# A change to a kernel

A Trainium2 kernel in raw Bass. Each change is traced through the code before it is run; then its result is given, and at the end why.

## The inputs

From the reference program:

~~~python
kernel_name = 'mk_gnn_resnorm_d4_gnn_r32_a80f78'
~~~

The reference program's inputs, by name, type and shape:

~~~text
x: float32 [3125, 128]
src: int32 [100000]
dst: int32 [100000]
edge_attr_64: float32 [100000, 64]
edge_weight: float32 [100000]
node_type_100: int32 [3125]
L0_gnn_Ws: float32 [5, 128, 128]
L0_gnn_bs: float32 [5, 128]
L1_gnn_W1: float32 [128, 128]
L1_gnn_as1: float32 [4, 32]
L1_gnn_ad1: float32 [4, 32]
L1_gnn_b1: float32 [128]
L1_gnn_W2: float32 [128, 128]
L1_gnn_as2: float32 [4, 32]
L1_gnn_ad2: float32 [4, 32]
L1_gnn_b2: float32 [128]
L1_gnn_W3: float32 [128, 128]
L1_gnn_as3: float32 [1, 128]
L1_gnn_ad3: float32 [1, 128]
L1_gnn_b3: float32 [128]
L2_gnn_emb: float32 [100, 128]
L2_gnn_Wd: float32 [64, 128]
L2_gnn_bd: float32 [128]
L2_gnn_Wc: float32 [256, 128]
L2_gnn_bc: float32 [128]
L3_gnn_W1: float32 [128, 128]
L3_gnn_b1: float32 [128]
L3_gnn_W2: float32 [128, 128]
L3_gnn_b2: float32 [128]
~~~

## The kernel

This version passes the check below. Parts that the changes do not touch are left out, as marked.

~~~python
from contextlib import ExitStack
import numpy as np
import concourse.bass as bass
from concourse import mybir
P = 128
N, E, D = 3125, 100000, 128
NB = -(-N // P)
NP_ = NB * P
T = 784
EP = P * T
SLOTS = 4
CT = 14
CT0 = 7
NRBF = 64
SKIP = 1 << 20
BIG = 3.0e38
GB = 3
NG = -(-NB // GB)
# ... lines 19 to 21 left out
WD = 32
# ... lines 23 to 33 left out
GR = 512
NLIST = -(-NB // 2)
NGR = EP // GR + NLIST - 1
SEG = NGR // NLIST
NPOS = NGR * GR
SRC = 2 * P
LO = 2 * P
NHI = NPOS // LO
# ... lines 42 to 55 left out
assert all((EP * i + NLIST * i * (GR - 1)) // (NLIST * GR) <= SEG * i for i in range(1, NLIST + 1))
CSCALE = 2.0 ** 40
NDEN = -(-NP_ // 512)
SZ = CT * (D + 2 * HEADS)
# ... lines 60 to 63 left out
for k, ps in enumerate(PASSES):
# ... lines 65 to 69 left out
GAT1, GAT2, GAT3, CF, GCN1, GCN2 = 5, 6, 7, 8, 9, 10
NDENSE = 11
POST = [range(0, 4), range(4, 7), range(7, NG)]
# ... lines 73 to 79 stand in the diff
        def sb(name, shape, dt=fp32):
            return ctx.enter_context(nc.sbuf_tensor(name, shape, dt))
        def sem(name):
            return ctx.enter_context(nc.semaphore(name))
        def dram(name, shape, dt=fp32):
            return nc.dram_tensor(name, shape, dt, kind="Internal").ap()
        table = {w: dram(f"table{w}", (NP_, w)) for w in (2 * D, D + 2 * HEADS)}
        runs = {w: dram(f"runs{w}", (EP, w)) for w in (D, D + 2 * HEADS)}
        adj = dram("adj", (NP_, NP_))
        runs_cf = dram("runs_cf", (EP, D))
# ... lines 90 to 96 stand in the diff
        dst_f, keep01, keepM, gate = (edges[:, q * T:(q + 1) * T] for q in range(4))
        src_i = edges[:, 4 * T:].bitcast(i32)
        idx = [sb(f"idx{b}", [P, CT], i32) for b in range(SLOTS)]
        GS = sb("GS", [P, 2 * SLOTS * SZ])
        G_all = GS[:, 0:SLOTS * SZ]
        G = [G_all[:, b * SZ:(b + 1) * SZ] for b in range(SLOTS)]
        S_all = GS[:, SLOTS * SZ:]
        S = [S_all[:, b * SZ:(b + 1) * SZ] for b in range(SLOTS)]
# ... lines 105 to 107 left out
        Hx = sb("Hx", [P, NB * (D + 8)])
        dst_i = Hx[:, 0:T].bitcast(i32)
        xT = sb("xT", [P, NP_])
        aggT = sb("aggT", [P, NP_])
        AGG = aggT[:, :].rearrange("p (b d) -> p b d", d=D)
        EMB = R[:, 0:NB * D].rearrange("p (b d) -> p b d", d=D)
        ad_e = sb("ad_e", [P, 4, NP_ // 4])
        ident = sb("ident", [P, P])
# ... lines 116 to 120 left out
        w_raw = aggT[:, 3 * T:3 * T + NL0 * D].rearrange("p (l d) -> p l d", d=D)
# ... lines 122 to 128 left out
        aux = sb("aux", [P, 2 * CT0 * P + SLOTS * CT0 * NRBF])
        eaT_all = aux[:, 0:2 * CT0 * P]
        eaT = eaT_all[0:NRBF + 1, :].rearrange("p (h n) -> p h n", h=2)
        ea_all = aux[:, 2 * CT0 * P:]
# ... lines 133 to 141 left out
        key_hot = [Hx[:, t * (KEYS // 2):(t + 1) * (KEYS // 2)].bitcast(bf16) for t in range(GE)]
# ... lines 143 to 147 left out
        counts = aggT[:, :]
        stairs = GS[:, 4 * GE * P + 2 * GE * NSLOT:4 * GE * P + 2 * GE * NSLOT + 3 * NSLOT]
        steps = stairs[:, 2 * NSLOT:3 * NSLOT]
        rows_a = [GS[:, q * GE * P:(q + 1) * GE * P] for q in range(4)]
        item_t = [GS[:, 4 * GE * P + q * GE * NSLOT:4 * GE * P + (q + 1) * GE * NSLOT] for q in range(2)]
        H0 = T * NLIST
        T1 = 200
        place_flat = GS[:, 2 * SLOTS * SZ - H0:]
        place_sb = place_flat.rearrange("p (t s) -> p t s", s=NLIST)
        assert 2 * SLOTS * SZ - H0 >= 2 * SZ and 2 * SLOTS * SZ - H0 + T1 * NLIST >= SLOTS * SZ
        hsplit = GS[:, H0:H0 + NLIST * HW // 2].bitcast(bf16)
        hsplit4 = hsplit.rearrange("p (b q d) -> p b q d", q=SPLIT, d=D)
# ... lines 160 to 166 stand in the diff
        V_sb = [xT[:, 512 + b * GR:512 + (b + 1) * GR] for b in range(4)]
        best = [R[:, 0:NB * D], ad_flat[:, 0:NB * D]]
        end_idx = Hx[:, GE * KEYS // 2:GE * KEYS // 2 + NLIST * NB].bitcast(i32)
        grp_list = Hx[0:1, GE * KEYS // 2 + NLIST * NB:GE * KEYS // 2 + NLIST * NB + NGR].bitcast(i32)
        l_of, src1, dst1, ldst = (ad_flat[:, q * T:(q + 1) * T] for q in range(4))
        l_eq, l_pos, l_prev, l_last = (xT[:, q * T:(q + 1) * T] for q in range(4))
        pos_hi, pos_val, pos_at = (aggT[:, q * T:(q + 1) * T] for q in range(3))
        pos_act = aggT[:, T:3 * T].rearrange("p (q t) -> p q t", t=T)
        lists = X[:, :, :].rearrange("p b d -> p (b d)")[:, 2400:3200]
        kept = aggT[:, 3 * T + NL0 * D:3 * T + NL0 * D + 208]
# ... lines 177 to 182 left out
        hi_hot = [[ring[:, t * (NHI // 2):(t + 1) * (NHI // 2)].bitcast(fp16) for t in range(CT0)] for ring in (xflat, R)]
        lo_hot_s = [[ring[:, CT0 * NHI // 2 + t * (LO // 2):CT0 * NHI // 2 + (t + 1) * (LO // 2)].bitcast(fp16) for t in range(CT0)] for ring in (xflat, R)]
        lo_far = [xflat[:, 2400 + q * LO:2400 + (q + 1) * LO] for q in range(2)]
        sort_col = [R[:, 2400 + q * 2 * CT0:2400 + (q + 1) * 2 * CT0].rearrange("p (q t) -> p q t", t=CT0) for q in range(2)]
# ... lines 187 to 193 stand in the diff
        dst_row = [S_all[:, j * NP_:(j + 1) * NP_] for j in range(2)]
        pos_exp = [R[:, 0:NP_], xT[:, :]]
# ... lines 196 to 201 stand in the diff
        nodes = sb("nodes", [P, 16, NB])
        nodes_i = sb("nodes_i", [P, 3, NB], i32)
        edge_i = sb("edge_i", [P, 5], i32)
# ... lines 205 to 225 left out
        tmpg = GS[:, 2 * NP_ + 8 * NB * 4:2 * NP_ + 8 * NB * 4 + GB * D].rearrange("p (b d) -> p b d", d=D)
        tmp_h = [GS[:, 8192 + q * GB * D:8192 + (q + 1) * GB * D].rearrange("p (b d) -> p b d", d=D) for q in range(2)]
# ... lines 228 to 230 left out
        na = GS[:, 2 * NP_:2 * NP_ + 8 * NB * 4].rearrange("p (q n) -> p q n", q=8)
        PS = ctx.enter_context(nc.psum_tensor("PS", [P, 8, 512], fp32))
# ... lines 233 to 266 left out
        aggT_ps = sem("aggT_ps")
        aggT_sb = sem("aggT_sb")
# ... lines 269 to 295 left out
        cf_in = sem("cf_in")
        cf_ready = sem("cf_ready")
# ... lines 298 to 308 left out
        sort_ready = sem("sort_ready")
# ... lines 310 to 338 left out
        rows_ps = sem("rows_ps")
        rows_sb = sem("rows_sb")
        pair_exp = sem("pair_exp")
# ... lines 342 to 347 stand in the diff
        acc_T = sem("acc_T")
        acc_used = sem("acc_used")
        den_ps = sem("den_ps")
# ... lines 351 to 360 left out
        def blocks(g):
            return range(GB * g, min(NB, GB * g + GB))
        def span(g):
            return slice(blocks(g)[0], blocks(g)[-1] + 1)
# ... lines 365 to 372 left out
        def ps_rows(bank, g, w):
            return PS[:, bank, 0:w * len(blocks(g))].rearrange("p (b w) -> p b w", w=w)
        def psum_row():
            return PS[:, 0:7, :].rearrange("p k c -> p (k c)")[:, 0:NP_]
# ... lines 377 to 390 left out
        def adj_tile(q):
            slot = adj_slot(q)[0]
            return (G_all, S_all)[slot // 2][:, (slot % 2) * NP_:(slot % 2 + 1) * NP_]
# ... lines 394 to 404 left out
        def _(sp):
# ... lines 406 to 412 left out
            with nc.allow_non_contiguous_dma(reason="small vector, once"):
# ... lines 414 to 416 left out
            with nc.allow_non_contiguous_dma(reason="small vectors, once"):
# ... lines 418 to 443 left out
            def store_table(k, rw):
                for g in range(NG):
                    sp.wait_ge(h_sb, NG * k + g + 1)
                    sp.dma_start(node_rows(table[rw])[:, span(g), 0:WIDTH[k]], rows(Hx, WIDTH[k])[:, span(g), :]).then_inc(table_stored, 16)
# ... lines 448 to 458 left out
            def groups_io(z):
                def bring(q):
# ... lines 461 to 465 left out
                    sp.dma_start(keep8[:, at], srt_keep[g0 * GR:(g0 + 4) * GR].rearrange("(o e) -> o e", o=1).to_broadcast([P, 4 * GR])).then_inc(quad_in[h], 16)
                    if z == 0:
                        sp.dma_start(src8[:, at], srt_src[g0 * GR:(g0 + 4) * GR].rearrange("(o e) -> o e", o=1).to_broadcast([P, 4 * GR])).then_inc(quad_in[h], 16)
                    else:
                        sp.dma_start(hot8[:, 4 * h:4 * h + 4, :], hot_rows[g0:g0 + 4, :, :].rearrange("g p e -> p g e")).then_inc(quad_in[h], 16)
                def store_rows(i):
                    sp.wait_ge(group_sb, z * NGR + i + 1)
                    sp.dma_start(vrow[P + i * GR:P + (i + 1) * GR, :].rearrange("(p j) f -> p (j f)", j=4), T_sb[i % 4]).then_inc(row_stored[i % 4], 16)
                if z == 0:
                    sp.wait_ge(sort_ready, 1)
                    sp.dma_start(srt_src.rearrange("(p e) -> p e", p=QH), src_out).then_inc(sort_stored, 16)
                    sp.dma_start(srt_keep.rearrange("(p e) -> p e", p=QH), keep_out).then_inc(sort_stored, 16)
# ... lines 478 to 532 left out
            for g in range(NG):
                sp.wait_ge(end_in[g], 16 * len(blocks(g)) * NPASS)
            sp.wait_ge(item_stored, 16 * NSLOT)
            for q in range(4 * NB):
# ... lines 537 to 540 left out
                elif NB + 2 <= q < 2 * NB:
                    sp.wait_ge(pair_w, q - NB - 1)
                elif 2 * NB <= q < 2 * NB + SLOTS:
                    sp.wait_ge(pair_w, NB)
# ... lines 545 to 547 left out
            for g in range(NG):
# ... lines 549 to 551 left out
                if full:
                    sp.dma_start(out[a:a + full * P, :].rearrange("(b p) d -> p b d", p=P), X[:, blocks(g)[0]:blocks(g)[0] + full, :]).then_inc(out_stored, 16)
                    n_out += 1
                if n % P:
                    sp.dma_start(out[a + full * P:a + n, :], X[0:n % P, blocks(g)[0] + full, :]).then_inc(out_stored, 16)
# ... lines 557 to 559 left out
        def _(gp):
            count = 0
            def link(ins):
                nonlocal count
                count += 1
                ins.then_inc(chain_g, 1)
                gp.wait_ge(chain_g, count)
# ... lines 567 to 621 left out
            for k, ps in enumerate(PASSES):
# ... lines 623 to 629 left out
                if H:
                    gp.wait_ge(zero_stored, 32)
                    hv = rows(Hx, rw)
                    for b in range(NB):
                        if b % GB == 0:
                            gp.wait_ge(h_sb, NG * k + b // GB + 1)
# ... lines 636 to 689 left out
        def _(act):
# ... lines 691 to 697 left out
            def transposed(dst, ps_sem, sb_sem, g, n0):
                m = P * len(blocks(g))
                act.wait_ge(ps_sem, n0 + g + 1)
                if g == 0 and sb_sem is xT_sb and n0:
                    act.wait_ge(h_ps, n0)
                nc.scalar.copy(dst[:, GB * P * g:GB * P * g + m], PS[:, g % 2, 0:m]).then_inc(sb_sem, 1)
# ... lines 704 to 732 left out
            def item_keys(k, c):
# ... lines 734 to 739 left out
                for t in range(GE + 1):
                    if t < GE:
                        nc.scalar.activation(key_act[t], iota_n, ACT.Abs, bias=key_col[:, t:t + 1], scale=-1.0).then_inc(key_step, 1)
                    if t:
                        act.wait_ge(key_step, step + 1 + t)
                        nc.scalar.activation(key_act[t - 1], key_act[t - 1], ACT.Relu, bias=small[:, 31:32], scale=-CSCALE).then_inc(key_ready, 1)
# ... lines 746 to 765 left out
            def sort_lows(c, b):
# ... lines 767 to 772 left out
                for t in range(CT0 + 1):
                    if t < CT0:
# ... lines 775 to 778 left out
                        nc.scalar.activation(lo_far[t % 2], iota_n[:, 0:LO], ACT.Abs, bias=sort_col[q][:, 1, t:t + 1], scale=sort_col[q][:, 0, t:t + 1]).then_inc(key_step, 1)
# ... lines 780 to 786 left out
            for k, ps in enumerate(PASSES):
# ... lines 788 to 842 left out
                if kind == "gat":
# ... lines 844 to 849 left out
                    for q, groups in enumerate(POST):
                        act.wait_ge(post_arg, len(POST) * (k - GAT1) + q + 1)
                        cs = slice(span(groups[0]).start * H, span(groups[-1]).stop * H)
                        nc.scalar.activation(na[:, 4:6, cs], na[:, 2:4, cs], ACT.Exp).then_inc(post_exp, 1)
                        for g in groups:
                            layer_function(ACT.Relu, k, g)
# ... lines 856 to 863 stand in the diff
            act.wait_ge(rows_sb, 2)
            hx = rows(Hx, WIDTH[GAT3])
            for m in range(NB):
                if m >= 2:
# ... lines 868 to 873 stand in the diff
            act.wait_ge(pair_max, NB)
            nc.scalar.copy(den_rows, PS[0:NDEN, 7, :])
            nc.scalar.copy(xT[:, :], psum_row()).then_inc(acc_sb, 1)
# ... lines 877 to 890 left out
        def _(pe):
            pe.wait_ge(ready_const, 1)
            pe.wait_ge(part_ready, 1)
            nc.tensor.matmul(PS[:, 5, 0:P], small[:, 1:2].to_broadcast([P, P]), ident[:, :], start=True, stop=True)
            nc.tensor.matmul(PS[:, 5, P:P + 1], shift[:, :], small[:, 1:2], start=True, stop=True).then_inc(part_rows, 1)
            pe.wait_ge(part_ready, 2)
            nc.tensor.matmul(PS[:, 5, 2 * P:3 * P], small[:, 8:9].to_broadcast([P, P]), ident[:, :], start=True, stop=True).then_inc(part_rows, 1)
# ... lines 898 to 904 left out
            def dense(d):
                src, w = src_of(d), WIDTH[d]
                for g in range(NG):
# ... lines 908 to 911 left out
                    for n, b in enumerate(blocks(g)):
                        ins = nc.tensor.transpose(PS[:, g % 2, n * P:(n + 1) * P], src[:, b, :], ident[:, :])
# ... lines 914 to 917 left out
            def product(d, g):
# ... lines 919 to 922 left out
                for n, b in enumerate(blocks(g)):
                    o = PS[:, 2 + (NG * d + g) % 2, n * w:(n + 1) * w]
                    ins = nc.tensor.matmul(o, xT[:, b * P:(b + 1) * P], WR[:, d, 0:w], start=True, stop=(d != CF))
                    if d == CF:
                        ins = nc.tensor.matmul(o, aggT[:, b * P:(b + 1) * P], WR[:, NDENSE, 0:w], start=False, stop=True)
                ins.then_inc(h_ps, 1)
            weight(nc.tensor.transpose(PS[:, 4, 0:D], w_raw[:, 0, :], ident[:, :]))
            dense(0)
            for l in range(1, NL0):
                weight(nc.tensor.transpose(PS[:, 4, 0:D], w_raw[:, l, :], ident[:, :]))
            pe.wait_ge(att_ready, 1)
            for j, h in enumerate((HEADS, HEADS, 1)):
                weight(nc.tensor.transpose(PS[:, 4, 0:D], WR[:, GAT1 + j, 0:D], ident[:, :]))
# ... lines 936 to 939 left out
            for q in range(WPB):
                last_dst = WD * q + WD - 1
                ins = nc.tensor.matmul(PS[:, 5, q * NB:(q + 1) * NB], ident[:, last_dst:last_dst + 1].to_broadcast([P, P]), nd(N_CNT),
# ... lines 943 to 945 left out
            nc.tensor.matmul(PS[:, 7, 0:NLIST], small[:, 30:31].to_broadcast([P, P]), lists[:, 0:NLIST], start=True, stop=True)
            nc.tensor.matmul(PS[:, 7, 16:16 + NLIST], tri[:, :], lists[:, 0:NLIST], start=True, stop=True)
            nc.tensor.transpose(PS[0:NLIST, 7, 32:32 + P], lists[:, 16:16 + NLIST], ident[:, :]).then_inc(lists_ps, 1)
            pe.wait_ge(lists_step, LISTS_LAST)
            nc.tensor.transpose(PS[:, 7, 160:160 + NLIST], lists[0:NLIST, 200:200 + P], ident[0:NLIST, 0:NLIST]).then_inc(lists_ps, 1)
            pe.wait_ge(item_step, ITEMS_CHOSEN)
            nc.tensor.transpose(PS[0:NW - 1, 5, 0:P], win[:, 0, 0:NW - 1], ident[:, :]).then_inc(hi_ps, 1)
            pe.wait_ge(lists_step, LISTS_PLACED)
            pe.wait_ge(hi_taken, 1)
            def group_gather(z, i):
# ... lines 956 to 963 left out
                for m in range(2):
                    for q in range(SPLIT):
                        ins = nc.tensor.matmul(PS[:, i % 4, :], h_stage[i % 4][:, (m * SPLIT + q) * D:(m * SPLIT + q + 1) * D],
                                               hot[i % 8][:, m * GR:(m + 1) * GR],
# ... lines 968 to 1003 left out
            for k, ps in enumerate(PASSES):
# ... lines 1005 to 1013 left out
                if kind == "first":
                    pe.wait_ge(h_sb, NG)
                    def filters(i, first=False):
                        for b in range(SLOTS):
# ... lines 1018 to 1022 left out
                            for t in range(CT0):
                                ins = nc.tensor.transpose(PS[0:NRBF, t // 4, (t % 4) * P:(t % 4 + 1) * P],
                                                          ea[b][:, t * NRBF:(t + 1) * NRBF], ident[:, :])
# ... lines 1026 to 1035 left out
                    def sort_chunk(c, b, first=False, last=False):
                        for t in range(CT0):
                            pe.wait_ge(sort_hot, c * CT0 + t + 1)
                            pe.wait_ge(key_ready, c * CT0 + t + 1)
                            for j in range(2):
                                ins = nc.tensor.matmul(PS[:, 6 + j, 0:NHI], lo_hot_s[b % 2][t][:, j * P:(j + 1) * P], hi_hot[b % 2][t],
                                                       start=(first and t == 0), stop=(last and t == CT0 - 1), skip_group_check=True)
# ... lines 1043 to 1052 left out
                    sort_chunk(T // CT0 - 1, SLOTS - 1, last=True)
# ... lines 1054 to 1068 left out
                last = s_rows(SLOTS - 1, ps)[:, ps["CT"] - 1, :]
                ins = nc.tensor.transpose(PS[:, tail_bank(ps), 0:P], last[:, 0:D], ident[:, :])
                if kind == "first":
                    ins = nc.tensor.transpose(PS[:, 5, P:2 * P], s_cf(SLOTS - 1)[:, CT0 - 1, :], ident[:, :])
                if H:
                    nc.tensor.transpose(PS[0:H, 6, P:2 * P], last[:, D:D + H], ident[:, :])
                    ins = nc.tensor.transpose(PS[0:H, 6, 2 * P:3 * P], last[:, D + H:D + 2 * H], ident[:, :])
# ... lines 1076 to 1080 left out
                if kind == "first":
                    pe.wait_ge(sort_sb, 1)
                    for j in range(2):
                        for q in range(4):
                            c = (q % 2) * LO + j * P
                            ins = nc.tensor.transpose(PS[0:QH, 6 + q // 2, c:c + P],
                                                      sorted_sb[:, j * NHI:(j + 1) * NHI].rearrange("p (h q) -> p q h", q=4)[:, q, :], ident[:, :])
                    ins.then_inc(sort_T, 1)
                pe.wait_ge(tail_V, nth + 1)
                ins = nc.tensor.transpose(PS[:, tail_bank(ps), 0:P], V[:, 0:P], ident[:, :])
                if kind == "first":
                    ins = nc.tensor.transpose(PS[:, 5, P:2 * P], V2[:, 0:P], ident[:, :])
                if H:
                    nc.tensor.transpose(PS[:, 6, P:P + H], dV[0:H, 0:P], ident[0:H, 0:H])
                    ins = nc.tensor.transpose(PS[:, 6, 2 * P:2 * P + H], mV[0:H, 0:P], ident[0:H, 0:H])
                ins.then_inc(tail_C, 1)
                if kind == "first":
                    pe.wait_ge(item_step, ITEMS_FLOAT)
                    for q in range(2):
                        for t in range(GE):
                            for half, m in ((0, P), (1, NSLOT - P)):
                                c = t % 2 * NSLOT + half * P
                                nc.tensor.transpose(PS[:, 4 * q + t // 2, c:c + m],
                                                    rows_a[2 * q + half][0:m, t * P:(t + 1) * P], ident[0:m, 0:m])
                    nc.tensor.matmul(PS[:, 3, NSLOT:2 * NSLOT], small[0:NW - 1, 30:31].to_broadcast([NW - 1, P]), steps[0:NW - 1, :], start=True, stop=True).then_inc(item_ps, 1)
                    pe.wait_ge(item_step, ITEMS_TAKEN)
            dense(GAT3)
            pe.wait_ge(dense_step, DENSE_MIN)
# ... lines 1109 to 1122 stand in the diff
                    pe.wait_ge(max_used, g - 1)
                for n, b in enumerate(blocks(g)):
                    ins = nc.tensor.transpose(PS[:, g % 2, n * P:(n + 1) * P], big_max[:, b * P:(b + 1) * P], ident[:, :])
                ins.then_inc(max_T, 1)
            pe.wait_ge(dense_step, DENSE_ROWS)
            for j, q in enumerate((N_ROW1, N_ROW2)):
                if j:
                    pe.wait_ge(rows_sb, 1)
                for b in range(NB):
                    ins = nc.tensor.matmul(PS[:, b // 4, (b % 4) * P:(b % 4 + 1) * P], nodes[:, q, b:b + 1].to_broadcast([P, P]),
# ... lines 1133 to 1150 stand in the diff
            ins.then_inc(den_ps, 1)
            for g in range(NG):
                if g >= 2:
                    pe.wait_ge(acc_used, g - 1)
                for n, b in enumerate(blocks(g)):
                    ins = nc.tensor.transpose(PS[:, g % 2, n * P:(n + 1) * P], xT[:, b * P:(b + 1) * P], ident[:, :])
# ... lines 1157 to 1159 left out
            for r in range(2):
# ... lines 1161 to 1163 left out
                for m in range(NB):
                    q = (2 + r) * NB + m
                    adj_wait(pe, q)
                    for c in range(0, NP_, 512):
                        n = min(512, NP_ - c)
                        ins = nc.tensor.matmul(PS[:, c // 512, 0:n], rows(Hx, D)[:, m, :], adj_tile(q)[:, c:c + n],
# ... lines 1170 to 1174 left out
                for g in range(NG):
                    if g >= 2:
                        pe.wait_ge(gcn_out, r * NG + g - 1)
                    for n, b in enumerate(blocks(g)):
                        ins = nc.tensor.transpose(PS[:, g % 2, n * P:(n + 1) * P], xT[:, b * P:(b + 1) * P], ident[:, :])
# ... lines 1180 to 1182 left out
        def _(dve):
            vec = nc.vector
            count = 0
            def link(ins):
                nonlocal count
                count += 1
                ins.then_inc(chain_v, 1)
                dve.wait_ge(chain_v, count)
            def tt(o, a, b, op):
                return vec.tensor_tensor(o, a, b, op)
            def ts(o, a, s1, s2, op0, op1=None):
                return vec.tensor_scalar(o, a, s1, s2, op0, op1) if op1 is not None else vec.tensor_scalar(o, a, s1, None, op0)
            link(vec.memset(ad_e[:, :, :], 0.0))
            link(vec.memset(FX2[:, :], -BIG))
# ... lines 1197 to 1199 left out
            link(vec.memset(small[:, 30:31], 1.0))
            link(vec.memset(small[:, 31:32], CSCALE))
            link(vec.memset(keep_run[:, :], -BIG))
# ... lines 1203 to 1205 left out
            link(vec.memset(mV[:, 0:1], -BIG))
# ... lines 1207 to 1211 left out
            link(ts(small[:, 1:2], dst_f[:, T - 1:T], 1.0, None, ALU.add))
            ts(small[:, 2:3], dst_f[:, 0:1], 1.0, None, ALU.add).then_inc(part_ready, 1)
# ... lines 1214 to 1216 left out
            link(ts(keepM[:, :], keepM[:, :], BIG, None, ALU.mult))
# ... lines 1218 to 1220 left out
            link(vec.tensor_copy(small[:, 3:4], PS[:, 5, P:P + 1]))
            link(ts(nd(N_T0), nval[:, :], 1.0, None, ALU.add))
# ... lines 1223 to 1225 left out
            link(ts(nd(N_P), nd(N_P), float(P - 1), None, ALU.min))
            vec.tensor_copy(nodes_i[:, 2, :], nd(N_P)).then_inc(p_ready, 1)
            link(tt(small[:, 4:5], small[:, 2:3], small[:, 3:4], ALU.is_equal))
            link(tt(small[:, 5:6], small[:, 1:2], small[:, 2:3], ALU.is_equal))
            tt(small[:, 8:9], small[:, 4:5], small[:, 5:6], ALU.mult).then_inc(part_ready, 1)
            eqf = aggT[:, 0:T]
            link(ts(eqf, dst_f[:, :], dst_f[:, 0:1], None, ALU.is_equal))
            link(vec.tensor_reduce(small[:, 6:7], eqf, AX.X, ALU.add))
            link(tt(small[:, 7:8], small[:, 6:7], small[:, 0:1], ALU.add))
            link(ts(small[:, 7:8], small[:, 7:8], -1.0, None, ALU.add))
            link(ts(small[:, 9:10], small[:, 4:5], -float(SKIP), float(SKIP), ALU.mult, ALU.add))
            link(tt(small[:, 9:10], small[:, 9:10], small[:, 7:8], ALU.add))
            link(vec.tensor_copy(edge_i[:, 0:1], small[:, 7:8]))
            link(vec.tensor_copy(edge_i[:, 1:2], small[:, 9:10]))
# ... lines 1240 to 1243 left out
            link(ts(kBM[:, :], kBM[:, :], BIG, None, ALU.mult))
            dve.wait_ge(setup_in, 16 * N_SETUP)
            for j, h in enumerate((HEADS, HEADS, 1)):
# ... lines 1247 to 1253 left out
            def dense_out(d, g):
                hx = rows(Hx, WIDTH[d])
# ... lines 1256 to 1290 left out
            ts(gate[:, :], gate[:, :], -float(np.pi) / 5.0, float(np.pi) / 2.0, ALU.mult, ALU.add).then_inc(root_arg, 1)
# ... lines 1292 to 1294 left out
            for b in range(NB):
                dve.wait_ge(ends_rows[b % SLOTS], 16 * (b // SLOTS + 1))
                o = place_flat[:, (b % 2) * T:(b % 2 + 1) * T]
                vec.tensor_scalar(o, ends_buf[b % SLOTS].bitcast(i32), nval[:, b:b + 1], 0.0, ALU.is_le, ALU.add,
                                  accum_out=nodes[:, N_CNT, b:b + 1]).then_inc(ends_used, 1)
                dve.wait_ge(ends_used, b + 1)
            link(ts(nd(N_T0), nd(N_P), float(T), None, ALU.mult))
# ... lines 1302 to 1311 left out
            link(ts(nd(N_T1), nd(N_HAS), -float(SKIP), float(SKIP), ALU.mult, ALU.add))
# ... lines 1313 to 1317 left out
            def lists_of():
# ... lines 1319 to 1332 left out
                link(vec.scalar_tensor_tensor(src1, l_of, -float(SRC), src1, ALU.mult, ALU.add))
# ... lines 1334 to 1337 left out
                for m in range(NLIST):
                    link(vec.tensor_scalar(l_is[m], l_of, float(m), 0.0, ALU.is_equal, ALU.add, accum_out=tot[:, m:m + 1]))
# ... lines 1340 to 1355 left out
                link(ts(size, size, float(GR - 1), None, ALU.add))
                floor_of(start, size, 1.0 / GR, tmp_i, tmp)
# ... lines 1358 to 1360 left out
                link(ts(start, start, float(GR), None, ALU.mult))
# ... lines 1362 to 1376 left out
                link(vec.memset(keep01[:, 0:1], 0.0))
                link(ts(l_eq, l_prev, 1.0, None, ALU.is_equal))
                link(vec.scalar_tensor_tensor(pos_val, l_eq, float(GR), src1, ALU.mult, ALU.add))
                link(ts(l_pos, l_pos, -1.0, None, ALU.add))
# ... lines 1381 to 1395 stand in the diff
                out_i = n3(1600, 0)
                base = l_base.unsqueeze(1).to_broadcast([P, NB, NLIST])
                dve.wait_ge(emb_rows, 32 * NB)
                link(ts(nd(N_T0), nd(N_CNT), 1.0, None, ALU.min))
                link(tt(own, cn, base, ALU.subtract))
                link(tt(own, own, nd(N_T0).unsqueeze(2).to_broadcast([P, NB, NLIST]), ALU.mult))
                link(vec.memset(back[:, 0:1, :], 0.0))
                link(vec.tensor_copy(back[:, 1:NB, :], own[:, 0:NB - 1, :]))
                dve.sem_inc(lists_step, 1)
                dve.wait_ge(lists_ps, LISTS_SHIFTED)
                link(tt(by, own, PS[:, 0, 0:NB * NLIST].rearrange("p (b s) -> p b s", s=NLIST), ALU.subtract))
                dve.sem_inc(lists_step, 1)
                link(ts(by, by, 1.0, None, ALU.min))
                link(tt(own, own, base, ALU.add))
                link(ts(own, own, float(P - 1), None, ALU.add))
                link(tt(own, own, by, ALU.mult))
                for r in range(NLIST):
                    link(tt(by, own, l_pick[:, r:r + 1, :].to_broadcast([P, NB, NLIST]), ALU.mult))
# ... lines 1414 to 1421 left out
                for r in range(NLIST):
                    link(ts(by_list, grp, float(r), l_src[:, r:r + 1], ALU.is_equal, ALU.mult))
# ... lines 1424 to 1426 left out
            def item_list():
# ... lines 1428 to 1432 left out
                for q in range(WPB):
                    ins = ts(a.rearrange("p (b q) -> p b q", q=WPB)[:, :, q], nd(N_BLK), float(WPB), float(q), ALU.mult, ALU.add)
                link(ins)
                link(tt(hi, hi, a, ALU.add))
                iv = small[:, 16:18]
                cv = small[:, 18:20]
                link(ts(iv[:, 0:1], nval[:, 0:1], 0.0, None, ALU.add))
                link(ts(iv[:, 1:2], nval[:, 0:1], float(P), None, ALU.add))
# ... lines 1441 to 1444 left out
                link(ts(cv, cv, float(NGRP - 1), None, ALU.min))
# ... lines 1446 to 1452 left out
            def staircase():
# ... lines 1454 to 1460 left out
                ts(steps[0:NW - 1, :], iota_n[0:NW - 1, 0:NSLOT], small[0:NW - 1, 42:43], None, ALU.is_gt).then_inc(item_step, 1)
# ... lines 1462 to 1465 left out
                for q, o in enumerate((item_lo, three(key))):
# ... lines 1467 to 1476 left out
                link(vec.scalar_tensor_tensor(col, blk, -float(WPB), cb, ALU.mult, ALU.add))
                link(ts(col, col, float(WD), None, ALU.mult))
# ... lines 1479 to 1483 left out
                link(ts(cb, cb, -float(WD), None, ALU.mult))
                flat = eaT_all[:, 0:GE * NSLOT]
                fkey = ea_all[:, 0:GE * NSLOT]
                floor_of(fkey, flat, 1.0 / P, GS[:, SLOTS * SZ:SLOTS * SZ + GE * NSLOT].bitcast(i32), lo)
                link(vec.scalar_tensor_tensor(flat, fkey, -float(P), flat, ALU.mult, ALU.add))
                link(tt(three(key), three(key), cb.unsqueeze(1).to_broadcast([P, GE, NSLOT]), ALU.add))
                link(vec.scalar_tensor_tensor(fkey, fkey, float(WD), key, ALU.mult, ALU.add))
                link(ts(lo, key, 0.0, None, ALU.is_ge))
                link(ts(key, key, float(WD - 1), None, ALU.is_le))
# ... lines 1493 to 1501 left out
            vec.tensor_copy(small[0:NW - 1, 42:43], PS[0:NW - 1, 5, 0:1]).then_inc(hi_taken, 1)
            dve.wait_ge(ready_const, 2)
            has = nd(N_HAS).unsqueeze(2).to_broadcast([P, NB, D])
# ... lines 1505 to 1539 left out
            def add_item(item, col, bank=6):
                if not (isinstance(item, int) and item == 0):
                    dve.wait_ge(item_stored, item * 16)
                for j in range(NBANK):
                    n = min(512, KEYS - 512 * j)
                    s0, ns = 512 // WD * j, n // WD
                    own = counts.rearrange("p (s d) -> p s d", d=P)[:, s0:s0 + ns, bass.ds(col, WD)]
# ... lines 1547 to 1551 left out
            def group_scans(z):
                def source_hot(i):
# ... lines 1554 to 1559 left out
                    vec.tensor_scalar(hot[b][:, GR:2 * GR], src_row[b], small[:, 41:42], None, ALU.is_equal, saturate=False).then_inc(hot_made, 1)
# ... lines 1561 to 1594 left out
            def best_out(k, z):
                rv = rows(best[1], D)
                dve.wait_ge(best_max, (z + 1) * (NLIST - 2))
                def arrived(g):
                    dve.wait_ge(end_in[g], 16 * len(blocks(g)) * (k + 1))
                    link(tt(X[:, span(g), :], X[:, span(g), :], rv[:, span(g), :], ALU.max))
                if k < NL0 - 1:
                    for g in range(NG + 2):
                        if g < NG:
                            arrived(g)
                            tt(X[:, span(g), :], X[:, span(g), :], has[:, span(g), :], ALU.mult).then_inc(agg_ready, 1)
# ... lines 1606 to 1613 left out
            for k, ps in enumerate(PASSES):
# ... lines 1615 to 1638 left out
                def chunk(i, b, first):
# ... lines 1640 to 1692 left out
                    else:
# ... lines 1694 to 1712 left out
                        own = lambda t: sr[:, t, 0:D + H]
# ... lines 1714 to 1758 left out
                else:
                    mT = PS[0:H, 6, 2 * P:3 * P]
                    link(vec.tensor_tensor_scan(mV[0:H, 1:P + 1], kBM[0:H, :], mT, -BIG, ALU.min, ALU.max))
# ... lines 1762 to 1799 left out
                def arrived(g):
                    dve.wait_ge(end_in[g], 16 * len(blocks(g)) * (k + 1))
                if not H:
                    for g in range(NG + 2):
                        if g < NG:
                            arrived(g)
                            tt(X[:, span(g), :], rv[:, span(g), :], has[:, span(g), :], ALU.mult).then_inc(agg_ready, 1)
                        if g >= 2:
                            dense_out(k + 1, g - 2)
                else:
                    hx = rows(Hx, rw)
# ... lines 1811 to 1814 left out
                    link(tt(v3(0), hx[:, :, D:D + H], hx[:, :, D + H:D + 2 * H], ALU.add))
                    link(vec.scalar_tensor_tensor(v3(1), v3(0), 0.2, v3(0), ALU.mult, ALU.max))
                    link(ts(v3(7), hasH, BIG, -BIG, ALU.mult, ALU.add))
                    for q, groups in enumerate(POST):
# ... lines 1819 to 1836 left out
                        for g in groups:
                            gs, n = span(g), len(blocks(g))
                            bc = lambda q: v3(q, gs).unsqueeze(3).to_broadcast([P, n, H, C])
                            tt(v4d(X[:, gs, :]), v4d(rv[:, gs, 0:D]), bc(4), ALU.mult)
                            link(tt(v4d(tmpg[:, 0:n, :]), v4d(hx[:, gs, 0:D]), bc(5), ALU.mult))
# ... lines 1842 to 1848 left out
            hx = rows(Hx, WIDTH[GAT3])
            a_s, a_d = hx[:, :, D], hx[:, :, D + 1]
            vec.tensor_reduce(small[:, 20:21], a_s, AX.X, ALU.min).then_inc(dense_step, 1)
            link(vec.memset(den_pick, 0.0))
            link(vec.memset(den_pick[:, P - 1:P], 1.0))
# ... lines 1854 to 1861 stand in the diff
            for m in range(NB):
                adj_wait(dve, m)
                vec.scalar_tensor_tensor(big_max, adj_tile(m), nodes[:, N_POS, m:m + 1], big_max, ALU.min, ALU.max).then_inc(adj_used, 1)
                dve.wait_ge(adj_used, m + 1)
            dve.sem_inc(dense_step, 1)
            for g in range(NG):
                bs = slice(blocks(g)[0], blocks(g)[-1] + 1)
# ... lines 1869 to 1872 left out
            link(ts(nd(N_MAX), nd(N_MAX), small[:, 22:23], None, ALU.add))
            link(tt(nd(N_MAX), nd(N_MAX), a_d, ALU.add))
            link(vec.scalar_tensor_tensor(nd(N_MAX), nd(N_MAX), 0.2, nd(N_MAX), ALU.mult, ALU.max))
# ... lines 1876 to 1884 stand in the diff
                tt(w, w, pos_exp[m % 2], ALU.max).then_inc(pair_max, 1)
# ... lines 1886 to 1891 stand in the diff
            dve.wait_ge(den_ps, 1)
            full = NB // 4 * 4
            den4 = PS[:, 7, 0:32].rearrange("p (q c) -> p c q", c=8)[:, 0:NB // 4, :]
            four = lambda q: nodes[:, q, 0:full].rearrange("p (c q) -> p c q", q=4)
# ... lines 1896 to 1900 left out
            def attention_out(g):
                bs = span(g)
                dve.wait_ge(acc_T, g + 1)
                link(vec.scalar_tensor_tensor(X[:, bs, :], ps_rows(g % 2, g, D), 1.0 / CSCALE, own[:, bs, :], ALU.mult, ALU.add))
                dve.sem_inc(acc_used, 1)
                for b in blocks(g):
# ... lines 1907 to 1912 left out
            def gated_out(g):
                link(tt(X[:, span(g), :], rows(Hx, D)[:, span(g), :], XRES[:, span(g), :], ALU.add))
# ... lines 1915 to 1917 left out
            def gcn_base(r):
                d = GCN1 + r
                dve.wait_ge(h_sb, NG * (d + 1))
                link(tt(base, rows(Hx, D), nd(N_DINV).unsqueeze(2).to_broadcast([P, NB, D]), ALU.mult))
# ... lines 1922 to 1924 left out
            def gcn_sum(r, g):
                dve.wait_ge(gcn_T, r * NG + g + 1)
                for n, b in enumerate(blocks(g)):
# ... lines 1928 to 1939 left out
def kernel(**inputs):
# ... lines 1941 to 1946 left out
    for name, n, fill in (("x", NP_, 0), ("node_type_100", NP_, 0), ("src", EP, 0), ("dst", EP, N),
# ... lines 1948 to 1958 left out
~~~

## The check

Each version is built for the chip and then run in the instruction-level simulator with its race detector on. The run must end, and the outputs must be finite and agree with the reference within bounds. A version can fail by a data race, a semaphore race, a deadlock, NaN or inf, wrong values, a read of memory that it has not written, or a refusal by the build. The simulator fills memory that was never written with NaN and refuses most reads of bytes that still belong to an earlier tile.

## Change 1, to the kernel above

~~~diff
--- before.py
+++ after.py
@@ -73,7 +73,7 @@
 WIDTH = [D] * NL0 + [D + 2 * HEADS, D + 2 * HEADS, D + 2] + [D] * 3
 def program(nc, A, out):
     fp32, i32, i16, bf16 = mybir.dt.float32, mybir.dt.int32, mybir.dt.int16, mybir.dt.bfloat16
-    fp16, fp8 = mybir.dt.float16, mybir.dt.float8e4
+    fp16, fp8, u8 = mybir.dt.float16, mybir.dt.float8e4, mybir.dt.uint8
     ALU, ACT, AX = mybir.AluOpType, mybir.ActivationFunctionType, mybir.AxisListType
     ctx = ExitStack()
     with ctx:
@@ -90,7 +90,7 @@
         starts_ad = dram("starts_ad", (EP, HEADS))
         place = dram("place", (EP, NLIST))
         vrow = dram("vrow", (NPOS + P, D))
-        srt_src = dram("srt_src", (NPOS,), bf16)
+        srt_src = dram("srt_src", (NPOS,), u8)
         srt_keep = dram("srt_keep", (NPOS,), bf16)
         hot_rows = dram("hot_rows", (NGR, P, 2 * GR), fp8)
         edges = sb("edges", [P, 5 * T + SLOTS * CT])
@@ -160,7 +160,7 @@
         hot8 = GS[:, 0:2048].bitcast(fp8).rearrange("p (g e) -> p g e", e=2 * GR)
         keep8 = GS[:, 2048:4096].bitcast(bf16)
         T_sb = [GS[:, 4096 + b * GR:4096 + (b + 1) * GR] for b in range(4)]
-        src8 = GS[:, 6144:8192].bitcast(bf16)
+        src8 = GS[:, 6144:7168].bitcast(u8)
         h_stage = [GS[:, 8192 + b * (HW // 2):8192 + (b + 1) * (HW // 2)].bitcast(bf16) for b in range(4)]
         hot = [hot8[:, b, :] for b in range(8)]
         keep_row, src_row = ([ring[:, b * GR:(b + 1) * GR] for b in range(8)] for ring in (keep8, src8))
@@ -187,7 +187,7 @@
         sorted_sb = xT[:, 0:2 * NHI]
         QH = NHI // 4
         start_f = Hx[0:QH, 0:4 * LO]
-        src_out = Hx[0:QH, 4 * LO:6 * LO].bitcast(bf16)
+        src_out = Hx[0:QH, 4 * LO:5 * LO].bitcast(u8)
         keep_out = Hx[0:QH, 6 * LO:8 * LO].bitcast(bf16)
         ends_buf = [xflat[:, b * T:(b + 1) * T] for b in range(SLOTS)]
         big_max = xT[:, :]
@@ -196,6 +196,7 @@
         soft_w = [ad_flat, X[:, :, :].rearrange("p b d -> p (b d)"), edges[:, 0:NP_]]
         den_rows = aux[0:NDEN, 0:512]
         den_pick = aux[:, 512:512 + 2 * P]
+        w_two = [aux[:, 768:768 + 2560], GS[:, 2 * NP_:2 * NP_ + NP_ - 2560]]
         nval = sb("nval", [P, NB])
         ztype = sb("ztype", [P, NB], i32)
         small = sb("small", [P, 64])
@@ -342,6 +343,8 @@
         pair_max = sem("pair_max")
         pair_w = sem("pair_w")
         pair_mm = sem("pair_mm")
+        pair_two = sem("pair_two")
+        two_mm = sem("two_mm")
         self_arg = sem("self_arg")
         self_exp = sem("self_exp")
         acc_sb = sem("acc_sb")
@@ -856,8 +859,6 @@
                 else:
                     for g in range(NG):
                         layer_function(ACT.Silu, k, g)
-            for g in range(NG):
-                transposed(aggT, aggT_ps, aggT_sb, g, 0)
             for j in range(2):
                 act.wait_ge(rows_ps, j + 1)
                 nc.scalar.copy(dst_row[j], psum_row()).then_inc(rows_sb, 1)
@@ -868,6 +869,7 @@
                     act.wait_ge(pair_max, m - 1)
                 if m >= 3:
                     act.wait_ge(pair_mm, m - 2)
+                    act.wait_ge(pair_two, 2 * ((m - 3) // 2 + 1))
                 nc.scalar.activation(pos_exp[m % 2], dst_row[0], ACT.Exp, bias=hx[:, m, D:D + 1])
                 nc.scalar.activation(soft_w[m % 3], dst_row[1], ACT.Exp, bias=nodes[:, N_NEG, m:m + 1]).then_inc(pair_exp, 1)
             act.wait_ge(pair_mm, NB)
@@ -1109,14 +1111,6 @@
             nc.tensor.transpose(PS[0:1, 7, 0:P], small[:, 20:21], ident[:, :]).then_inc(min_ps, 1)
             pe.wait_ge(dense_step, DENSE_ONE)
             nc.tensor.matmul(PS[:, 7, P:P + 1], ones_row[0:1, :], small[0:1, 21:22], start=True, stop=True).then_inc(min_ps, 1)
-            pe.wait_ge(cf_ready, 1)
-            for g in range(NG):
-                if g >= 2:
-                    pe.wait_ge(aggT_sb, g - 1)
-                for n, b in enumerate(blocks(g)):
-                    ins = nc.tensor.transpose(PS[:, g % 2, n * P:(n + 1) * P], AGG[:, b, :], ident[:, :])
-                ins.then_inc(aggT_ps, 1)
-            pe.wait_ge(aggT_sb, NG)
             pe.wait_ge(dense_step, DENSE_MAX)
             for g in range(NG):
                 if g >= 2:
@@ -1133,18 +1127,35 @@
                                            ident[:, :], start=True, stop=True)
                 ins.then_inc(rows_ps, 1)
             pe.wait_ge(rows_sb, 2)
+            pe.wait_ge(cf_ready, 1)
+            for g in range(NG):
+                if g >= 2:
+                    pe.wait_ge(aggT_sb, g - 1)
+                for n, b in enumerate(blocks(g)):
+                    ins = nc.tensor.transpose(PS[:, g % 2, n * P:(n + 1) * P], AGG[:, b, :], ident[:, :])
+                ins.then_inc(aggT_ps, 1)
+            pe.wait_ge(aggT_sb, NG)
             hx = rows(Hx, WIDTH[GAT3])
+            def den_sums(w, first, last):
+                for j in range(NDEN):
+                    n = min(512, NP_ - 512 * j)
+                    own = w[0][:, 512 * j:512 * j + n] if j < 5 else w[1][:, 512 * (j - 5):512 * (j - 5) + n]
+                    ins = nc.tensor.matmul(PS[:, 7, 0:n], den_pick[:, P - 1 - j:2 * P - 1 - j], own,
+                                           start=(first and j == 0), stop=(last and j == NDEN - 1), skip_group_check=True)
+                return ins
             for m in range(NB):
                 pe.wait_ge(pair_w, m + 1)
                 for c in range(0, NP_, 512):
                     n = min(512, NP_ - c)
-                    nc.tensor.matmul(PS[:, c // 512, 0:n], hx[:, m, 0:D], soft_w[m % 3][:, c:c + n],
-                                     start=(m == 0), stop=(m == NB - 1))
-                for j in range(NDEN):
-                    n = min(512, NP_ - 512 * j)
-                    ins = nc.tensor.matmul(PS[:, 7, 0:n], den_pick[:, P - 1 - j:2 * P - 1 - j], soft_w[m % 3][:, 512 * j:512 * j + n],
-                                           start=(m == 0 and j == 0), stop=(m == NB - 1 and j == NDEN - 1), skip_group_check=True)
-                ins.then_inc(pair_mm, 1)
+                    ins = nc.tensor.matmul(PS[:, c // 512, 0:n], hx[:, m, 0:D], soft_w[m % 3][:, c:c + n],
+                                           start=(m == 0), stop=(m == NB - 1))
+                if m < NB - 1:
+                    ins.then_inc(pair_mm, 1)
+                if m == NB - 1 or m % 2 == 0 and m:
+                    q = m // 2
+                    pe.wait_ge(pair_two, 2 * q)
+                    den_sums(w_two, q == 1, False).then_inc(two_mm, 1)
+            den_sums([soft_w[(NB - 1) % 3][:, 0:2560], soft_w[(NB - 1) % 3][:, 2560:NP_]], False, True).then_inc(pair_mm, 1)
             pe.wait_ge(acc_sb, 1)
             for q in range(4):
                 ins = nc.tensor.transpose(PS[:, 7, 8 * q:8 * q + NDEN], den_rows[:, q * P:(q + 1) * P], ident[0:NDEN, 0:NDEN])
@@ -1381,15 +1392,16 @@
                 floor_of(pos_hi, l_pos, 1.0 / LO, l_prev.bitcast(i32), l_eq)
                 link(vec.scalar_tensor_tensor(pos_at, pos_hi, float(LO), l_pos, ALU.mult, ALU.subtract))
                 link(tt(pos_at, pos_at, pos_val, ALU.mult))
-                link(ts(small[:, 40:41], nval[:, 0:1], 1.0, None, ALU.add))
-                link(ts(small[:, 41:42], nval[:, 0:1], float(P + 1), None, ALU.add))
+                link(ts(small[:, 40:41], nval[:, 0:1], 0.0, None, ALU.add))
+                link(ts(small[:, 41:42], nval[:, 0:1], float(P), None, ALU.add))
                 dve.sem_inc(lists_step, 1)
             def sorted_out():
                 dve.wait_ge(sort_T, 1)
                 v = PS[0:QH, 6:8, :].rearrange("p k c -> p (k c)")
                 link(ts(start_f, v, float(GR), -2.0, ALU.is_ge, ALU.mult))
-                link(vec.scalar_tensor_tensor(src_out, start_f, GR / 2.0, v, ALU.mult, ALU.add))
-                ts(keep_out, start_f, 1.0, BIG, ALU.add, ALU.mult).then_inc(sort_ready, 1)
+                link(ts(keep_out, start_f, 1.0, BIG, ALU.add, ALU.mult))
+                link(vec.scalar_tensor_tensor(start_f, start_f, GR / 2.0, v, ALU.mult, ALU.add))
+                ts(src_out, start_f, -1.0, 0.0, ALU.add, ALU.max).then_inc(sort_ready, 1)
             def ends_of():
                 n3 = lambda a, b: ad_flat[:, a:a + NB * NLIST].rearrange("p (b s) -> p b s", s=NLIST)
                 cn, own, back, by = n3(0, 0), n3(400, 0), n3(800, 0), n3(1200, 0)
@@ -1854,8 +1866,6 @@
             dve.wait_ge(min_ps, 1)
             vec.tensor_reduce(small[0:1, 21:22], PS[0:1, 7, 0:P], AX.X, ALU.min).then_inc(dense_step, 1)
             link(vec.memset(big_max, 0.0))
-            dve.wait_ge(cf_in, 16 * NB)
-            tt(AGG[:, :, :], AGG[:, :, :], has, ALU.mult).then_inc(cf_ready, 1)
             dve.wait_ge(min_ps, 2)
             link(ts(small[:, 22:23], PS[:, 7, P:P + 1], -1.0, None, ALU.add))
             link(ts(nd(N_POS), a_s, small[:, 22:23], None, ALU.subtract))
@@ -1876,9 +1886,15 @@
             link(tt(nd(N_ROW1), a_d, nd(N_MAX), ALU.subtract))
             link(ts(nd(N_NEG), a_s, 0.2, None, ALU.mult))
             vec.scalar_tensor_tensor(nd(N_ROW2), a_d, 0.2, nd(N_MAX), ALU.mult, ALU.subtract).then_inc(dense_step, 1)
+            dve.wait_ge(cf_in, 16 * NB)
+            tt(AGG[:, :, :], AGG[:, :, :], has, ALU.mult).then_inc(cf_ready, 1)
             link(tt(nd(N_E1), a_s, a_d, ALU.add))
             link(vec.scalar_tensor_tensor(nd(N_E1), nd(N_E1), 0.2, nd(N_E1), ALU.mult, ALU.max))
             tt(nd(N_SELF), nd(N_E1), nd(N_MAX), ALU.subtract).then_inc(self_arg, 1)
+            for g in range(NG):
+                m = P * len(blocks(g))
+                dve.wait_ge(aggT_ps, g + 1)
+                vec.tensor_copy(aggT[:, GB * P * g:GB * P * g + m], PS[:, g % 2, 0:m]).then_inc(aggT_sb, 1)
             for m in range(NB):
                 w = soft_w[m % 3]
                 dve.wait_ge(pair_exp, m + 1)
@@ -1886,6 +1902,13 @@
                 adj_wait(dve, NB + m)
                 dve.wait_ge(pair_max, m + 1)
                 vec.scalar_tensor_tensor(w, w, 2.0, adj_tile(NB + m), ALU.min, ALU.mult).then_inc(pair_w, 1)
+                if m % 2:
+                    dve.wait_ge(pair_w, m + 1)
+                    if m > 1:
+                        dve.wait_ge(two_mm, m // 2)
+                    last = soft_w[(m - 1) % 3]
+                    tt(w_two[0], last[:, 0:2560], w[:, 0:2560], ALU.add).then_inc(pair_two, 1)
+                    tt(w_two[1], last[:, 2560:NP_], w[:, 2560:NP_], ALU.add).then_inc(pair_two, 1)
             dve.wait_ge(self_exp, 1)
             own = rows(R, D)
             link(tt(own, hx[:, :, 0:D], nd(N_SELF).unsqueeze(2).to_broadcast([P, NB, D]), ALU.mult))
~~~

### Trace

1. Inventory, in diff order.
- `u8` name; `srt_src` becomes u8 in DRAM.
- `src8` becomes `GS[:, 6144:7168]` as u8; `src_out` becomes `Hx[0:QH, 4*LO:5*LO]` as u8.
- New `w_two` in `aux[:, 768:3328]` and `GS[:, 6400:7040]`; new semaphores `pair_two`, `two_mm`.
- ACT loses the aggT copies and gains a `pair_two` wait.
- PE moves the AGG transposes after the rows (banks 0, 1); denominator matmuls (bank 7) now run on pair sums; `pair_mm` increments move.
- `small[:, 40:42]` become p and p+128; `sorted_out` is rewritten.
- DVE moves the `cf_ready` multiply, takes over the aggT copies, and adds the pair sums.

2. u8 sizes. NB = 25, NP_ = 3200, NG = 9, NLIST = 13, NGR = 196 + 12 = 208, NPOS = 106496, NHI = 416, QH = 104. `src_out` holds 256 × 4 = 1024 u8 per partition, and NPOS / 104 = 1024. `src8` holds 1024 × 4 = 4096 u8, eight rows of 512. A quad brings 4·GR = 2048 elements, half of it. Every shape agrees.

3. Encoding. Does every value fit a byte and still match? The sorted value is 512·start + src1, and the old comparison against p+1 and p+129 means src1 is 1..256, with 0 for an empty position. `start_f` is −2 at a start, so `start_f * 256 + v` removes 512. Then `-1.0, 0.0, ALU.add, ALU.max` gives 0..255. 256 becomes 255, and p+128 for p = 127 is 255. The match holds, and fp32 to u8 is exact on these integers.

4. Empty positions formerly matched no row; now 0 matches row 0 of the first block. Can this enter a maximum? Their keep is `(0 + 1) * BIG`, so their value is maximised into the running state, where formerly 0 was. That earlier 0 would already have spoiled any all-negative segment still to be read, so the earlier program needs the empties to lie after a list's last end. NPOS rounds each list up to groups of 512, which places them there by the printed size arithmetic (`size + GR - 1`, divided by GR). The next list's start has keep −BIG and resets the state. The new value is a finite feature row. The position code is partly left out, but nothing printed lets such a position be gathered.

5. `sorted_out` order. `link(ts(keep_out, start_f, ...))` completes before `start_f` is overwritten in place; that write is linked before `ts(src_out, ...)`, which increments `sort_ready`. SP waits for 1 before storing both. `scalar_tensor_tensor` has one PSUM input, `v`, which the Trainium skill permits for VectorE. `keep_out` at columns 1536..2047 is disjoint from `src_out` at 1024..1279.

6. Moved AGG work. DVE: DENSE_ROWS increment, wait `cf_in`, multiply, `cf_ready`, self terms, then nine copies. PE: rows, `rows_sb` 2, `cf_ready` 1, transposes. ACT: rows copies need only `rows_ps`. No cycle. For g = 0 the bank-0 write follows `rows_sb` 2, hence both ACT reads. For g = 2, `aggT_sb` ≥ 1 says bank 0 was copied out. For g = 8, `aggT_sb` ≥ 7 covers group 6 in bank 0. DVE's copy of group g writes columns 384g onward, exactly those that the transposes counted by `aggT_ps` g+1 have read. `aggT_sb` ≥ 9 precedes the pair matmuls into banks 0..6, so no bank is shared.

7. What did the removed ACT block order? ACT's next writes, the row copies and the pair loop, go to S_all, R, xT, `ad_flat`, X and edges. They now follow `rows_ps`, which follows DENSE_ROWS and the max transposes on PE, so `big_max` (xT) has no pending reader. DENSE constants do not shift, since `cf_ready` is a separate semaphore.

8. `w_two` space. `den_pick` ends at aux 768, and aux has 1792 + 1792 = 3584 columns, so 3328 fits. In GS, `na` spans 8·25·4 = 800 columns for four heads, so SZ = 14·136 = 1904 and G_all is 7616 wide. Adjacency tiles occupy 0..6399 and 7616..14015. Columns 6400..7039 lie between. Their old use, `na`, ends with DVE's own reads in the last gat pass, and ACT's Exp there is ordered by `post_exp`, whose consumption precedes GAT3's dense work. Some aux aliases are left out; none printed is live here.

9. Pair sums, DVE. At m = 1: waits `pair_w` 2, so both operands are complete, then writes both halves, giving `pair_two` 2. At m = 3: waits `two_mm` 1, so the first sum has been read. At m = 13: `two_mm` 6. At m = 23: `two_mm` 11, ending at `pair_two` 24. The self wait on `pair_w` closes the same-engine read-after-write.

10. PE. The denominator runs at m = 2, 4, …, 24 with q = 1..12, waiting `pair_two` 2, 4, …, 24: twelve pairs, (0,1) to (22,23). Block 24 is alone, and the last `den_sums` takes `soft_w[0]`. All 25 blocks count once. Columns: five pieces of 512 make 2560, then 512 and 128 in the second half. The start flag occurs only at q = 1, j = 0, on a full 512-column bank, so the other six rows' products accumulate; stop falls on the last.

11. Reuse of `soft_w` by ACT. m = 3 overwrites block 0: `pair_mm` ≥ 1 and `pair_two` ≥ 2. m = 4 overwrites block 1: 2 and 2. m = 5 overwrites block 2: 3 and 4. m = 24 overwrites block 21: 22 and 22. Each pair's two reads are complete before either operand is replaced.

12. Can the three engines lock? ACT 5 needs DVE's sum at 3, which needs `two_mm` 1, hence PE at m = 2, needing `pair_w` 3 and `pair_two` 2. DVE at 3 also needs `pair_exp` 4, from ACT 3, which needs `pair_two` 2 and `pair_mm` 1. All are earlier events. At the end, PE at 24 needs `pair_w` 25 and `pair_two` 24; DVE at 24 has no sum. `pair_mm` reaches 24 + 1 = 25 after the last denominator matmul, and matmuls complete in program order per the Trainium skill's TensorE page. ACT's `pair_mm` NB wait therefore covers bank 7 too.

13. Operands. The new adds take two SBUF fp32 inputs from partition 0, so no quadrant mismatch arises. Each of the new semaphores has one incrementing engine and monotone waits, leaving no ambiguous meeting.

14. Weighing. The riskiest access is the refill of `w_two` while PE may read it, closed by `dve.wait_ge(two_mm, m // 2)`; `soft_w` reuse is closed by the `pair_two` wait. Residual risk lies in unseen aliases of aux and in the empty positions. The forecast is that the version passes.

Verdict before the run: it passes the check (chance of passing: 83 in 100).

### Result

The version passed the check. It also gave the right result on a Trainium2 chip.

## Why change 1 passed

A near version failed with a data race:

~~~text
RaceCondition: Single-core race (core 0)
WRITE(ad_e) without proper synchronization with prior op READ(ad_e) which is DVE instruction #10030, but this WRITE is only synchronized with DVE instructions through #10028.
Prior Instruction I-98800 : DVE TensorTensor wait:S[pair_w]>=2 out=[dt.float32@aux_set+768:[[3584, 128], [1, 2560]]] in=[dt.float32@ad_e_set:[[3200, 128], [1, 2560]], dt.float32@X_set:[[3200, 128], [1, 2560]]] op=AluOpType.add  update:S[pair_two]++1
[cut]
~~~

From that version to this one:

~~~diff
--- before.py
+++ after.py
@@ -870,5 +870,5 @@
                 if m >= 3:
                     act.wait_ge(pair_mm, m - 2)
-                    act.wait_ge(pair_two, 2 * ((m - 2) // 2))
+                    act.wait_ge(pair_two, 2 * ((m - 3) // 2 + 1))
                 nc.scalar.activation(pos_exp[m % 2], dst_row[0], ACT.Exp, bias=hx[:, m, D:D + 1])
                 nc.scalar.activation(soft_w[m % 3], dst_row[1], ACT.Exp, bias=nodes[:, N_NEG, m:m + 1]).then_inc(pair_exp, 1)
~~~

The weakest place is the reuse of the three `soft_w` buffers. Before the change, DVE made a weight block and PE alone read the finished block, so `act.wait_ge(pair_mm, m - 2)` protected it. Now DVE's pair sums also read the finished blocks, later than the `pair_max` and `pair_w` increments.

The line that keeps this right is `act.wait_ge(pair_two, 2 * ((m - 3) // 2 + 1))`. Before ACT writes block m over block m−3, it requires both halves of the sum that holds block m−3. At m = 3 that is 2, at m = 4 it is 2, at m = 5 it is 4, and at m = 24 it is 22.

The near version computed `2 * ((m - 2) // 2)`, which is 0 at m = 3. ACT could then overwrite `soft_w[0]` while DVE's first sum still read it. The message names this read: a TensorTensor after `pair_w` 2 that reads `ad_e` and `X`, writes `aux`, and increments `pair_two`. The later write is to `ad_e`, synchronised with DVE only through #10028, short of #10030. Every odd m was short in the same way (m = 5 asked for 2 where 4 is needed); even m was not.

The deciding rule comes from the code and the message: a buffer may be refilled by one engine only after a wait that covers its last reader on every other engine.

The trace in hindsight. The forecast was right. Step 11 decided it: it computed the `pair_two` threshold at m = 3, 4, 5 and 24 and matched each to the sum that reads the block being replaced. Step 9 closed the matching reuse of `w_two` through `two_mm`, and step 12 showed that the added waits form no cycle.

Step 4 rested on left-out position code for the empty positions, and step 8 on left-out aliases of `aux` and on the value of `HEADS`; the pass settles these for the check's run, and the chip gave the right result on its own run.

To carry over. When a change gives a rotating buffer a second reader on another engine, compute the refill wait for odd and even trips, and check that each covers the new reader's last access as well as the old one's.
